# A change to a kernel

A Trainium2 kernel in raw Bass. Each change is traced through the code before it is run; then its result is given, and at the end why.

## The inputs

From the reference program:

~~~python
kernel_name = 'mk_gnn_resnorm_d2_gnn_r64_6af5fe'
~~~

The reference program's inputs, by name, type and shape:

~~~text
x: float32 [512, 128]
src: int32 [16896]
dst: int32 [16896]
edge_type_3: int32 [16896]
edge_weight: float32 [16896]
L0_gnn_conv1_wih: float32 [512, 128]
L0_gnn_conv1_whh: float32 [512, 128]
L0_gnn_conv1_bih: float32 [512]
L0_gnn_conv1_bhh: float32 [512]
L0_gnn_conv1_wl: float32 [128, 128]
L0_gnn_conv1_bl: float32 [128]
L0_gnn_conv1_wr: float32 [128, 128]
L0_gnn_conv2_wih: float32 [512, 128]
L0_gnn_conv2_whh: float32 [512, 128]
L0_gnn_conv2_bih: float32 [512]
L0_gnn_conv2_bhh: float32 [512]
L0_gnn_conv2_wl: float32 [128, 128]
L0_gnn_conv2_bl: float32 [128]
L0_gnn_conv2_wr: float32 [128, 128]
L1_gnn_weight: float32 [3, 128, 128]
~~~

## The kernel

This version passes the check below. Parts that the changes do not touch are left out, as marked.

~~~python
from contextlib import ExitStack
import numpy as np
import concourse.bass as bass
from concourse import mybir
F32 = mybir.dt.float32
F16 = mybir.dt.float16
I32 = mybir.dt.int32
ACT = mybir.ActivationFunctionType
ALU = mybir.AluOpType
P = 128
H_SCALE = 2.0 ** 8
W_SCALE = 2.0 ** 7
G_SCALE = H_SCALE * W_SCALE
X_SCALE = 2.0 ** 4
WX_SCALE = G_SCALE / X_SCALE
EPS = 1e-5
LO = 32
WARM = 18
STEPS = 33
MODES = ("XXP" + "GGGP" * 6 + "G" * 6, "PPP" + "GGGP" * 6 + "G" * 6)
GATE_I, GATE_F, GATE_G, GATE_O = range(4)
BANKS = ((GATE_I, GATE_F), (GATE_G, GATE_O))
def build_program(nc, x, src, rel, turned_x, direct_rows, step_columns, src_cols, rel_cols, dst_cols, norm_cols,
                  bias_columns, bias_rows, turned_wih, turned_whh, turned_lin, bl, rgcn_w, out):
    N, C = x.shape
    E = src.shape[0]
    T = E // N
    NR = rgcn_w.shape[0]
    K = N // P
    G = 4 * C
    HN = N // 2
    DEEP, XDEEP = 5, 2
    def steps_of(modes):
        return [(l, t) for l in range(2) for t in range(T) if MODES[l][t] in modes]
    by_rows, by_x, from_x = steps_of("G"), steps_of("X"), steps_of("XP")
    fetched = steps_of("GX")
    by_pick = steps_of("P")
    PICKED = sorted({t for _, t in by_pick}, key=lambda t: (t < 2, t))
    tabled = [l for l in range(2) if "G" in MODES[l]]
    SLOTS = DEEP * K if by_rows else 12
    def of_x(l, t):
        return MODES[l][t] in "XP"
    def x_turn(l, t):
        return from_x.index((l, t))
    def x_slot(l, t, k):
        return by_x.index((l, t)) % XDEEP * K + k
    def x_fills(l, t):
        return by_x.index((l, t)) // XDEEP + 1
    def row_slot(l, t, k):
        return by_rows.index((l, t)) % DEEP * K + k
    def row_fills(l, t):
        return by_rows.index((l, t)) // DEEP + 1
    TILES = E // P
    NM = 12
    GR = NM // 2
    BLOCKS = TILES // NM + 1
    SIZES = (GR,) + (NM,) * (BLOCKS - 2) + (TILES - GR - NM * (BLOCKS - 2),)
    ENDS = ((0, GR),) + ((0, GR, NM),) * (BLOCKS - 2) + ((0, 4, 6),)
    PE_TILES = (6, 5, 4, 5, 4, 5, 4, 5, 4, 5, 5, 4)
    NPE, NG = max(PE_TILES), max(size - by_pe for size, by_pe in zip(SIZES, PE_TILES))
    FIRST = tuple(sum(SIZES[:c]) for c in range(BLOCKS))
    PE_FIRST = tuple(sum(PE_TILES[:c]) for c in range(BLOCKS + 1))
    PT = PE_FIRST[BLOCKS]
    GT = TILES - PT
    PICK_BLOCKS = (0, 5, 9, BLOCKS)
    PICK_PIECES = (3, 4, 1)
    AHEAD = 4
    UNDER_WAY, EDGES_UNDER_WAY = 3, 2
    assert C == P and len(PE_TILES) == BLOCKS and N == G and NM <= SLOTS and T == STEPS
    assert MODES[1][:2] == "PP" and MODES[0][:2] == "XX" and 2 in PICKED
    gate_table = [nc.dram_tensor(f"gate_table{l}", (N, G), F32, kind="Internal").ap() for l in range(2)]
    msg_table = nc.dram_tensor("msg_table", (N, NR * C), F32, kind="Internal").ap()
    msg_rows = msg_table.rearrange("n (r c) -> (n r) c", c=C)
    code_table = nc.dram_tensor("code_table", (PT, P), F16, kind="Internal").ap()
    with ExitStack() as ctx:
        early, recurrent_only = ctx.enter_context(ExitStack()), ctx.enter_context(ExitStack())
        def sb_early(name, shape, dt):
            return early.enter_context(nc.sbuf_tensor(name, shape, dt))
        def sb_recurrent(name, shape, dt):
            return recurrent_only.enter_context(nc.sbuf_tensor(name, shape, dt))
        def sb(name, shape, dt):
            return ctx.enter_context(nc.sbuf_tensor(name, shape, dt))
        def sem(name):
            return ctx.enter_context(nc.semaphore(name))
        def pair(name):
            return [sem(f"{name}_{h}") for h in range(2)]
        gates = ctx.enter_context(nc.psum_tensor("gates", [P, 2, 2, 2 * HN], F32))
        work = ctx.enter_context(nc.psum_tensor("work", [P, 4, 512], F32))
        gate_bank = [gates[:, b // 2, b % 2, :] for b in range(4)]
        table_bank = [[gate_bank[2], gate_bank[3], work[:, 2, :], work[:, 3, :]],
                      [gate_bank[0], gate_bank[1], gate_bank[2], work[:, 2, :]]]
        row_bank = [work[:, 0, :], work[:, 1, :]]
        sage_bank = [work[:, 2, 0:HN], work[:, 1, 0:HN]]
        x_bank = [gate_bank[3][:, 0:HN], work[:, 3, 0:HN]]
        pick_pair = {(1, 1): (gate_bank[3], work[:, 3, :])}
        sum_bank = [work[:, b, 0:HN] for b in (3, 2)]
        o_bank = [work[:, b, 0:HN] for b in (2, 3)]
        turned_bank = [work[:, b, 0:HN] for b in (1, 0)]
        whhT = [sb_early(f"whhT{l}", [P, G], F32) for l in range(2)]
        lin_in = sb_early("lin_in", [P, 4, C], F32)
        src_direct = sb_early("src_direct", [P, len(PICKED), N], I32)
        bias_in = sb_early("bias_in", [2, 2, G], F32)
        early.close()
        pick_onehot = [sb("pick_onehot0", [P, K, PE_FIRST[PICK_BLOCKS[1]] * P], F16)]
        msg_hi = sb("msg_hi", [P, AHEAD, GR, C], F16)
        wih_hi = [sb_recurrent(f"wih_hi{l}", [P, G], F16) for l in (1, 0)][::-1]
        wih_lo = [sb_recurrent(f"wih_lo{l}", [P, G], F16) for l in range(2)]
        src_onehot = sb_recurrent("src_onehot", [P, len(PICKED), K, N], F16)
        x_hi = sb_recurrent("x_hi", [P, K, C], F16)
        x_lo = sb_recurrent("x_lo", [P, K, C], F16)
        xg_hi = sb_recurrent("xg_hi", [P, 2, N], F16)
        xg_lo = sb_recurrent("xg_lo", [P, 2, N], F16)
        act_g = sb_recurrent("act_g", [P, 2, HN], F32)
        act_if = sb_recurrent("act_if", [P, 2, 2 * HN], F32)
        act_o = sb_recurrent("act_o", [P, 2, HN], F32)
        tanh_c = sb_recurrent("tanh_c", [P, 2, HN], F32)
        prod_ig = sb_recurrent("prod_ig", [P, 2, HN], F32)
        prod_fc = sb_recurrent("prod_fc", [P, 2, HN], F32)
        cell = sb_recurrent("cell", [P, 2, HN], F32)
        recurrent_only.close()
        last_onehot = sb("pick_onehot2", [P, K, (PT - PE_FIRST[PICK_BLOCKS[2]]) * P], F16)
        msg_lo = sb("msg_lo", [P, AHEAD, GR, C], F16)
        edge_rows = sb("edge_rows", [P, 2, NG, C], F32)
        msg_full = sb("msg_full", [P, 2, GR, C], F32)
        table2_sb = sb("table2_sb", [P, K, NR * C], F32)
        picked = sb("picked", [P, 2, NPE * P], F16)
        x2 = sb("x2", [P, K, C], F32)
        yT = sb("yT", [P, N], F32)
        aggT = sb("aggT", [P, N], F32)
        x2_hi = sb("x2_hi", [P, K, C], F16)
        x2_lo = sb("x2_lo", [P, K, C], F16)
        result = sb("result", [P, K, C], F32)
        kept_free = sb("kept_free", [P, 9216 // 4], F32)
        x_nodes = sb("x_nodes", [P, K, C], F32)
        pick_onehot += [sb("pick_onehot1", [P, K, (PE_FIRST[PICK_BLOCKS[2]] - PE_FIRST[PICK_BLOCKS[1]]) * P], F16), last_onehot]
        bias_parts = sb("bias_parts", [P, 2, G], F16)
        bias_in_cols = sb("bias_in_cols", [P, 2, 2, 4], F32)
        bias_cols = sb("bias_cols", [P, 2, 4], F32)
        bl1_col = sb("bl1_col", [P, 1], F32)
        bl2_col = sb("bl2_col", [P, 1], F32)
        bl2_rows = sb("bl2_rows", [P, C], F32)
        rgcn_sb = sb("rgcn_sb", [P, NR, C], F32)
        src_steps = sb("src_steps", [P, T, K], I32)
        src_edges = sb("src_edges", [P, GT], I32)
        rel_edges = sb("rel_edges", [P, GT], I32)
        msg_index = sb("msg_index", [P, GT], I32)
        src_tiles = sb("src_tiles", [PT, P], I32)
        rel_picked = sb("rel_picked", [P, PT], I32)
        norm_scaled = sb("norm_scaled", [P, PT], F32)
        pick_scale = sb("pick_scale", [P, NR, PT], F32)
        code_tiles = sb("code_tiles", [PT, P], F16)
        dst_edges = sb("dst_edges", [P, TILES], I32)
        norm_edges = sb("norm_edges", [P, TILES], F32)
        dst_f = sb("dst_f", [P, TILES], F32)
        ident = sb("ident", [P, P], F32)
        mean_of_rows = sb("mean_of_rows", [P, P], F32)
        ones16 = sb("ones16", [P, P], F16)
        zeros16 = sb("zeros16", [P, 512], F16)
        node_iota_i = sb("node_iota_i", [P, N], I32)
        node_iota = sb("node_iota", [P, N], F16)
        block_iota_i = sb("block_iota_i", [P, K], I32)
        block_iota = sb("block_iota", [P, K], F32)
        xT = sb("xT", [P, N], F32)
        xT_biased = sb("xT_biased", [P, N], F32)
        rgcn_centred = sb("rgcn_centred", [P, NR * C], F32)
        wihT = [sb(f"wihT{l}", [P, G], F32) for l in range(2)]
        whh_hi = [sb(f"whh_hi{l}", [P, G], F16) for l in range(2)]
        whh_lo = [sb(f"whh_lo{l}", [P, G], F16) for l in range(2)]
        linT = sb("linT", [P, 4, C], F32)
        rows = sb("rows", [P, SLOTS, G], F32)
        table_sb = rows[:, 0:K, :]
        h_full = sb("h_full", [P, 2, HN], F32)
        h_hi = sb("h_hi", [P, 2, HN], F16)
        h_lo = sb("h_lo", [P, 2, HN], F16)
        h1T = sb("h1T", [P, N], F32)
        pause = sb("pause", [P, 256], F32)
        stats = sb("stats", [P, K, 6], F32)
        mean_var = sb("mean_var", [P, K, 2], F32)
        eps_col = sb("eps_col", [P, 1], F32)
        std = sb("std", [P, K], F32)
        rstd = sb("rstd", [P, K], F32)
        rgcn_hi = sb("rgcn_hi", [P, NR * C], F16)
        rgcn_lo = sb("rgcn_lo", [P, NR * C], F16)
        dst_onehot = [rows[:, s // 2, s % 2 * (G // 2):(s % 2 + 1) * (G // 2)].bitcast(F16) for s in range(2 * NM)]
        code = sb("code", [P, PT * P], F16)
        x_rows = code[:, 0:XDEEP * K * C * 2].bitcast(F32).rearrange("p (s c) -> p s c", c=C)
        x_loaded = sem("x_loaded")
        wih_loaded = [sem(f"wih_loaded{l}") for l in range(2)]
        whh_loaded = [sem(f"whh_loaded{l}") for l in range(2)]
        bias_loaded = sem("bias_loaded")
        src_loaded = sem("src_loaded")
        cols_loaded = sem("cols_loaded")
        cols_ready = sem("cols_ready")
        lin_loaded = sem("lin_loaded")
        bl_loaded = sem("bl_loaded")
        rgcn_loaded = sem("rgcn_loaded")
        nodes_loaded = sem("nodes_loaded")
        edges_loaded = sem("edges_loaded")
        code_computed = sem("code_computed")
        code_stored = sem("code_stored")
        code_loaded = sem("code_loaded")
        ident_ready = sem("ident_ready")
        eps_ready = sem("eps_ready")
        paused = sem("paused")
        iota_ready = sem("iota_ready")
        edge_ready = sem("edge_ready")
        bias_zeroed = sem("bias_zeroed")
        bias_ready = sem("bias_ready")
        src_rows_loaded = sem("src_rows_loaded")
        onehot_built = sem("onehot_built")
        src_first_loaded = sem("src_first_loaded")
        rows_turned = sem("rows_turned")
        x_hi_ready = sem("x_hi_ready")
        x_lo_ready = sem("x_lo_ready")
        wih_hi_ready = sem("wih_hi_ready")
        wih_lo_ready = sem("wih_lo_ready")
        x_turned = sem("x_turned")
        x_gathered = [sem(f"x_gathered_{part}") for part in ("hi", "lo")]
        xg_hi_ready = sem("xg_hi_ready")
        xg_lo_ready = sem("xg_lo_ready")
        whh_hi_ready = sem("whh_hi_ready")
        whh_lo_ready = sem("whh_lo_ready")
        lin_ready = sem("lin_ready")
        warm_ready = sem("warm_ready")
        projected = sem("projected")
        table_taken = pair("table_taken")
        table_stored = sem("table_stored")
        landed = [sem(f"landed{s}") for s in range(DEEP * K)]
        gates0 = pair("gates0")
        gates1 = pair("gates1")
        gates_o = pair("gates_o")
        if_ready = pair("if_ready")
        g_ready = pair("g_ready")
        o_ready = pair("o_ready")
        ig_ready = pair("ig_ready")
        c_ready = pair("c_ready")
        tanh_ready = pair("tanh_ready")
        h_hi_ready = pair("h_hi_ready")
        h_full_ready = pair("h_full_ready")
        h_lo_ready = pair("h_lo_ready")
        sage_done = sem("sage_done")
        h1T_ready = sem("h1T_ready")
        ln = sem("ln")
        ln_std = sem("ln_std")
        x2_ready = sem("x2_ready")
        residual_ready = sem("residual_ready")
        mean_ready = sem("mean_ready")
        centred_ready = sem("centred_ready")
        turned_sum_done = sem("turned_sum_done")
        yT_ready = pair("yT_ready")
        msg_projected = sem("msg_projected")
        msg_taken = pair("msg_taken")
        msg_stored = sem("msg_stored")
        x2_hi_ready = sem("x2_hi_ready")
        x2_lo_ready = sem("x2_lo_ready")
        rgcn_hi_ready = sem("rgcn_hi_ready")
        rgcn_lo_ready = sem("rgcn_lo_ready")
        scales_ready = sem("scales_ready")
        x2_picked = sem("x2_picked")
        picked_taken = sem("picked_taken")
        multiplied = sem("multiplied")
        first_relation = sem("first_relation")
        second_relation = sem("second_relation")
        relations_added = sem("relations_added")
        edge_rows_in = [[sem(f"edge_rows_in{b}_{n}") for n in range(NG)] for b in range(2)]
        pick_onehot_ready = sem("pick_onehot_ready")
        msg_free = sem("msg_free")
        rows_taken = sem("rows_taken")
        msg_hi_ready = sem("msg_hi_ready")
        msg_lo_ready = sem("msg_lo_ready")
        onehot_ready = sem("onehot_ready")
        aggT_ready = sem("aggT_ready")
        agg_turned = sem("agg_turned")
        result_ready = sem("result_ready")
        result_stored = sem("result_stored")
        def tiles_of(c):
            return [(True, n) for n in range(PE_TILES[c])] + [(False, n) for n in range(SIZES[c] - PE_TILES[c])]
        def pool_first(c):
            return FIRST[c] - PE_FIRST[c]
        def edge_column(c, m):
            by_pe, n = tiles_of(c)[m]
            column = PE_FIRST[c] + n if by_pe else PT + pool_first(c) + n
            return slice(column, column + 1)
        def slot_fills(c, n):
            return sum(SIZES[b] - PE_TILES[b] > n for b in range(c % 2, c + 1, 2))
        def pick_region(c):
            region = sum(c >= b for b in PICK_BLOCKS[1:])
            return region, PE_FIRST[c] - PE_FIRST[PICK_BLOCKS[region]]
        def pick_parts(c):
            half = (PE_TILES[c] + 1) // 2
            return (0, half), (half, PE_TILES[c])
        product_bank = [gate_bank[0], gate_bank[1], work[:, 0, :], work[:, 2, :], work[:, 3, :], gate_bank[2]]
        def product_banks(c):
            return product_bank if c + 1 < BLOCKS else [*product_bank[:3], gate_bank[2]]
        def relation(c, n, r):
            return product_banks(c)[n][:, r * C:(r + 1) * C]
        def groups():
            return [(k, *group) for k, group in enumerate((c, first, end) for c, ends in enumerate(ENDS)
                                                          for first, end in zip(ends, ends[1:]))]
        def apart(t):
            return 3 <= t < T - 1
        def gate_place(t, h, gate):
            if gate == GATE_O and apart(t):
                return o_bank[h]
            b, q = divmod(sum(BANKS, ()).index(gate), 2)
            return gates[:, h, b, q * HN:(q + 1) * HN]
        def steps_apart(l, t):
            return sum(apart(u) for u in range(T)) * l + sum(apart(u) for u in range(t + 1))
        def table_owner(k):
            return 0 if k in (0, 3) else 1
        def picked_to(l, t, part):
            return pick_pair.get((l, t), (work[:, 0, :], work[:, 1, :]))[part]
        def landing(l, t, k):
            turn = fetched.index((l, t))
            return landed[turn % DEEP * K + k], 16 * (turn // DEEP + 1)
        def steps_done(l, t):
            return l * T + t + 1
        def store_half(engine, h):
            engine.wait_ge(result_ready, 2 * (h + 1))
            engine.dma_start(out[h * HN:(h + 1) * HN, :].rearrange("(k p) c -> p k c", p=P),
                             result[:, 2 * h:2 * (h + 1), :]).then_inc(result_stored, 16)
        block = ctx.enter_context(nc.Block())
        @block.sync
        def _(sp):
            def store_chunk(l, k):
                sp.wait_ge(table_taken[table_owner(k)], tabled.index(l) * (K // 2) + k // 2 + 1)
                sp.dma_start(gate_table[l][k * P:(k + 1) * P, :], table_sb[:, k, :]).then_inc(table_stored, 16)
            def load_rows(e):
                if e > 0:
                    sp.wait_ge(src_rows_loaded, 16 * e)
                sp.dma_start(src_direct[:, e, :], direct_rows[e, :].partition_broadcast(P)).then_inc(src_rows_loaded, 16)
            def behind_step(t):
                sp.wait_ge(h_full_ready[0], t + 1)
            sp.dma_start(src_steps[:, 0:2, :], step_columns[:, 0:2, :]).then_inc(src_first_loaded, 16)
            if tabled:
                sp.dma_start(bias_in[:, :, :], bias_rows).then_inc(bias_loaded, 16)
            sp.dma_start(bias_in_cols[:, :, :, :], bias_columns).then_inc(cols_loaded, 16)
            sp.dma_start(whhT[0][:, :], turned_whh[0]).then_inc(whh_loaded[0], 16)
            sp.dma_start(src_steps[:, 2:, :], step_columns[:, 2:, :]).then_inc(src_loaded, 16)
            load_rows(0)
            if 0 in tabled:
                for k in range(K):
                    store_chunk(0, k)
                sp.wait_ge(table_stored, 16 * K)
            else:
                sp.wait_ge(rows_turned, 4)
                sp.dma_start(xT[:, :], turned_x).then_inc(x_loaded, 16)
            load_rows(1)
            behind_step(1)
            sp.dma_start(src_tiles[:, :], src[0:PT * P].rearrange("(t p) -> t p", p=P)).then_inc(edges_loaded, 16)
            sp.dma_start(rel_picked[:, :], rel_cols[:, 0:PT]).then_inc(edges_loaded, 16)
            sp.dma_start(src_edges[:, :], src_cols[:, PT:]).then_inc(edges_loaded, 16)
            behind_step(2)
            sp.dma_start(rel_edges[:, :], rel_cols[:, PT:]).then_inc(edges_loaded, 16)
            sp.dma_start(dst_edges[:, :], dst_cols).then_inc(edges_loaded, 16)
            sp.dma_start(norm_edges[:, :], norm_cols).then_inc(edges_loaded, 16)
            behind_step(3)
            sp.dma_start(lin_in[:, :, :], turned_lin).then_inc(lin_loaded, 16)
            behind_step(4)
            load_rows(2)
            sp.wait_ge(code_computed, 1)
            sp.dma_start(code_table, code_tiles[:, :]).then_inc(code_stored, 16)
            behind_step(5)
            sp.dma_start(bl1_col[:, :], bl[0].rearrange("(p a) -> p a", a=1)).then_inc(bl_loaded, 16)
            sp.dma_start(bl2_col[:, :], bl[1].rearrange("(p a) -> p a", a=1)).then_inc(bl_loaded, 16)
            sp.dma_start(bl2_rows[:, :], bl[1].partition_broadcast(P)).then_inc(bl_loaded, 16)
            behind_step(6)
            sp.dma_start(wihT[1][:, :], turned_wih[1]).then_inc(wih_loaded[1], 16)
            behind_step(7)
            sp.dma_start(whhT[1][:, :], turned_whh[1]).then_inc(whh_loaded[1], 16)
            behind_step(8)
            load_rows(3)
            behind_step(9)
            sp.dma_start(rgcn_sb[:, :, :], rgcn_w.rearrange("r i o -> i r o")).then_inc(rgcn_loaded, 16)
            sp.wait_ge(code_stored, 16)
            for c in range(BLOCKS):
                behind_step(10 + 2 * c if c < 10 else 20 + c)
                if c in (1, 3, 5, 7, 8):
                    load_rows((1, 3, 5, 7, 8).index(c) + 4)
                sp.dma_start(code[:, PE_FIRST[c] * P:PE_FIRST[c + 1] * P],
                             code_table[PE_FIRST[c]:PE_FIRST[c + 1], :].rearrange("t p -> (t p)").partition_broadcast(P)
                             ).then_inc(code_loaded, 16)
            if 1 in tabled:
                for k in range(K):
                    store_chunk(1, k)
            for k in range(K):
                sp.wait_ge(msg_taken[k % 2], k // 2 + 1)
                sp.dma_start(msg_table[k * P:(k + 1) * P, :], table2_sb[:, k, :]).then_inc(msg_stored, 16)
            store_half(sp, 0)
            sp.wait_ge(result_stored, 32)
        @block.gpsimd
        def _(pool):
            pool.memset(ident[:, :], 0.0).then_inc(ident_ready, 1)
            pool.wait_ge(ident_ready, 1)
            pool.affine_select(out=ident[:, :], in_=ident[:, :], compare_op=ALU.not_equal, fill=1.0, base=0,
                               pattern=[[-1, P]], channel_multiplier=1).then_inc(ident_ready, 1)
            pool.iota(node_iota_i[:, :], pattern=[[1, N]], base=0, channel_multiplier=0).then_inc(iota_ready, 1)
            pool.iota(block_iota_i[:, :], pattern=[[P, K]], base=0, channel_multiplier=1).then_inc(iota_ready, 1)
            pool.wait_ge(iota_ready, 2)
            pool.tensor_copy(block_iota[:, :], block_iota_i[:, :]).then_inc(iota_ready, 1)
            pool.memset(eps_col[:, :], EPS).then_inc(eps_ready, 1)
            pool.wait_ge(src_first_loaded, 16)
            issued = [(l, t, k) for l, t in fetched for k in range(K)]
            for l, t in fetched:
                if (l, t) == (0, 2):
                    pool.wait_ge(src_loaded, 16)
                by_x_row = MODES[l][t] == "X"
                if by_x_row:
                    turn = by_x.index((l, t))
                    if turn >= XDEEP:
                        pool.wait_ge(rows_turned, 2 * (turn - XDEEP + 1))
                else:
                    turn = by_rows.index((l, t))
                    if turn == 0 or by_rows[turn - 1][0] != l:
                        pool.wait_ge(table_stored, 16 * K * (tabled.index(l) + 1))
                    if turn >= DEEP:
                        pool.wait_ge(gates1[1], steps_done(*by_rows[turn - DEEP]))
                for k in range(K):
                    at = issued.index((l, t, k))
                    if not by_x_row and at >= UNDER_WAY:
                        pool.wait_ge(*landing(*issued[at - UNDER_WAY]))
                    target, table = ((x_rows[:, x_slot(l, t, k), :], x) if by_x_row
                                     else (rows[:, row_slot(l, t, k), :], gate_table[l]))
                    if not by_x_row:
                        pool.memset(pause[:, :], 0.0).then_inc(paused, 1)
                        pool.wait_ge(paused, by_rows.index((l, t)) * K + k + 1)
                    pool.indirect_dma_start(target, None, table, bass.IndirectOffsetOnAxis(src_steps[:, t, k:k + 1], axis=0)
                                            ).then_inc(landing(l, t, k)[0], 16)
            pool.wait_ge(edge_ready, 2)
            pool.wait_ge(msg_stored, 16 * K)
            asked = [(c, n) for c in range(BLOCKS) for n in range(SIZES[c] - PE_TILES[c])]
            for c in range(BLOCKS):
                for n in range(SIZES[c] - PE_TILES[c]):
                    if c >= 3:
                        pool.wait_ge(rows_taken, pool_first(c - 2) + min(n + 1, SIZES[c - 2] - PE_TILES[c - 2]))
                    if pool_first(c) + n >= EDGES_UNDER_WAY:
                        landed, tile = asked[pool_first(c) + n - EDGES_UNDER_WAY]
                        pool.wait_ge(edge_rows_in[landed % 2][tile], 16 * slot_fills(landed, tile))
                    pool.indirect_dma_start(
                        edge_rows[:, c % 2, n, :], None, msg_rows,
                        bass.IndirectOffsetOnAxis(msg_index[:, pool_first(c) + n:pool_first(c) + n + 1], axis=0)
                        ).then_inc(edge_rows_in[c % 2][n], 16)
        @block.scalar
        def _(act):
            act.dma_start(wihT[0][:, :], turned_wih[0]).then_inc(wih_loaded[0], 16)
            if 0 in tabled:
                act.dma_start(xT[:, :], turned_x).then_inc(x_loaded, 16)
            act.dma_start(x_nodes[:, :, :], x.rearrange("(k p) c -> p k c", p=P)).then_inc(nodes_loaded, 16)
            act.preload_act_table(ACT.Sigmoid)
            def high_of_wih(l):
                act.wait_ge(wih_loaded[l], 16)
                act.activation(wih_hi[l][:, :], wihT[l][:, :], ACT.Copy, scale=WX_SCALE).then_inc(wih_hi_ready, 1)
            def high_of_x(half, nodes):
                act.activation(x_hi[:, half, :].rearrange("p k c -> p (k c)"), nodes, ACT.Copy, scale=X_SCALE
                               ).then_inc(x_hi_ready, 1)
            def take_x(l, t):
                i = x_turn(l, t)
                if MODES[l][t] == "X":
                    act.wait_ge(rows_turned, 2 * (by_x.index((l, t)) + 1))
                    act.activation(xg_hi[:, i % 2, :], row_bank[i % 2], ACT.Copy, scale=X_SCALE).then_inc(xg_hi_ready, 2)
                else:
                    act.wait_ge(x_gathered[0], by_pick.index((l, t)) + 1)
                    act.activation(xg_hi[:, i % 2, :], picked_to(l, t, 0), ACT.Copy).then_inc(xg_hi_ready, 2)
            def take_half(h):
                act.wait_ge(rows_turned, h + 1)
                act.activation(xg_hi[:, 0, h * HN:(h + 1) * HN], row_bank[h][:, 0:HN], ACT.Copy,
                               scale=X_SCALE).then_inc(xg_hi_ready, 1)
            def table_part(l, k):
                act.wait_ge(projected, tabled.index(l) * K + k + 1)
                act.activation(table_sb[:, k, :], table_bank[l][k], ACT.Copy, scale=G_SCALE).then_inc(table_taken[0], 1)
            high_of_wih(0)
            if 0 in tabled:
                table_part(0, 0)
            act.wait_ge(nodes_loaded, 16)
            high_of_x(slice(0, K), x_nodes[:, :, :].rearrange("p k c -> p (k c)"))
            act.wait_ge(whh_loaded[0], 16)
            act.activation(whh_hi[0][:, :], whhT[0][:, :], ACT.Copy, scale=W_SCALE).then_inc(whh_hi_ready, 1)
            if 0 in tabled:
                table_part(0, 3)
            take_half(0)
            take_half(1)
            def tanh_of_cell(h, counted):
                act.wait_ge(c_ready[h], counted)
                act.activation(tanh_c[:, h, :], cell[:, h, :], ACT.Tanh).then_inc(tanh_ready[h], 1)
            def high_of_h(h, counted):
                act.wait_ge(h_full_ready[h], counted)
                act.activation(h_hi[:, h, :], h_full[:, h, :], ACT.Copy).then_inc(h_hi_ready[h], 1)
            def gates_i_f(h, counted):
                act.wait_ge(gates0[h], counted)
                act.activation(act_if[:, h, :], gates[:, h, 0, :], ACT.Sigmoid, scale=1 / G_SCALE).then_inc(if_ready[h], 1)
            def biased_i_f(l, h, counted, wanted):
                act.wait_ge(gates0[h], counted)
                for gate in wanted:
                    ins = act.activation(act_if[:, h, gate * HN:(gate + 1) * HN], gates[:, h, 0, gate * HN:(gate + 1) * HN],
                                         ACT.Sigmoid, scale=1 / G_SCALE, bias=bias_cols[:, l, gate:gate + 1])
                ins.then_inc(if_ready[h], 1)
            def gate_g(h, counted, bias):
                act.wait_ge(gates1[h], counted)
                act.activation(act_g[:, h, :], gates[:, h, 1, 0:HN], ACT.Tanh, scale=1 / G_SCALE, bias=bias
                               ).then_inc(g_ready[h], 1)
            def gate_o(l, t, h, bias):
                if apart(t):
                    act.wait_ge(gates_o[h], steps_apart(l, t))
                act.activation(act_o[:, h, :], gate_place(t, h, GATE_O), ACT.Sigmoid, scale=1 / G_SCALE, bias=bias
                               ).then_inc(o_ready[h], 1)
            act.wait_ge(cols_ready, 1)
            for l in range(2):
                for t in range(T):
                    now = l * T + t + 1
                    bias_g, bias_o = ([bias_cols[:, l, gate:gate + 1] if of_x(l, t) else 0.0 for h in range(2)]
                                      for gate in (GATE_G, GATE_O))
                    if 0 < t < T - 1 and of_x(l, t + 1):
                        take_x(l, t + 1)
                    if l == 0 and 6 <= t < 10:
                        act.wait_ge(lin_loaded, 16)
                        act.activation(linT[:, t - 6, :], lin_in[:, t - 6, :], ACT.Copy,
                                       scale=(1 / H_SCALE, 1.0)[t % 2]).then_inc(lin_ready, 1)
                    if l == 0 and t == 12:
                        high_of_wih(1)
                    if l == 1 and t == 2:
                        act.activation(rgcn_hi[:, :], rgcn_sb[:, :, :].rearrange("p r c -> p (r c)"), ACT.Copy,
                                       scale=W_SCALE).then_inc(rgcn_hi_ready, 1)
                    def i_f(h):
                        if of_x(l, t):
                            biased_i_f(l, h, now, (GATE_I, GATE_F) if t > 0 else (GATE_I,))
                        else:
                            gates_i_f(h, now)
                    i_f(0)
                    gate_g(0, now, bias_g[0])
                    gate_o(l, t, 0, bias_o[0])
                    if t == 0:
                        tanh_of_cell(0, now)
                        if l == 0:
                            i_f(1)
                            high_of_h(0, now)
                        else:
                            high_of_h(0, now)
                            i_f(1)
                        gate_g(1, now, bias_g[1])
                        if l == 0:
                            take_x(0, 1)
                        gate_o(l, t, 1, bias_o[1])
                    else:
                        i_f(1)
                        gate_g(1, now, bias_g[1])
                        tanh_of_cell(0, now)
                        gate_o(l, t, 1, bias_o[1])
                        if t + 1 < T:
                            high_of_h(0, now)
                    tanh_of_cell(1, now)
                def sage_relu(h):
                    act.wait_ge(sage_done, h + 1)
                    act.activation(h1T[:, h * HN:(h + 1) * HN], sage_bank[h], ACT.Relu,
                                   bias=bl1_col[:, :]).then_inc(h1T_ready, 1)
                if l == 0:
                    act.wait_ge(bl_loaded, 48)
                    sage_relu(0)
                    sage_relu(1)
                    for h in range(2):
                        act.wait_ge(x_turned, h + 1)
                        high_of_x(slice(2 * h, 2 * h + 2), x_bank[h])
                    if 1 in tabled:
                        if 0 in tabled:
                            act.wait_ge(table_stored, 16 * K)
                        table_part(1, 0)
                        table_part(1, 3)
                    take_x(1, 0)
                    take_x(1, 1)
            act.preload_act_table(ACT.Sqrt)
            act.wait_ge(tanh_ready[1], 2 * T)
            act.wait_ge(turned_sum_done, 1)
            act.activation(yT[:, 0:HN], turned_bank[0], ACT.Copy).then_inc(yT_ready[0], 1)
            def norm_std(counted):
                act.wait_ge(ln, counted)
                act.activation(std[:, :], mean_var[:, :, 1], ACT.Sqrt, bias=eps_col[:, :]).then_inc(ln_std, 1)
            act.wait_ge(eps_ready, 1)
            norm_std(2 * K)
            def take_table(k):
                act.wait_ge(msg_projected, k + 1)
                act.activation(table2_sb[:, k, :], gate_bank[k][:, 0:NR * C], ACT.Copy, scale=rstd[:, k:k + 1]
                               ).then_inc(msg_taken[0], 1)
            def high_of_x2(half):
                act.wait_ge(x2_ready, 2 * half + 2)
                act.activation(x2_hi[:, 2 * half:2 * half + 2, :].rearrange("p k c -> p (k c)"),
                               x2[:, 2 * half:2 * half + 2, :].rearrange("p k c -> p (k c)"), ACT.Copy, scale=X_SCALE
                               ).then_inc(x2_hi_ready, 1)
            act.wait_ge(ln, 2 * K + 1)
            take_table(0)
            high_of_x2(0)
            high_of_x2(1)
            take_table(2)
            def take_picked(c):
                for h, (first, end) in enumerate(pick_parts(c)):
                    banks = work[:, 2 * h:2 * h + 2, :] if c == 0 else gates[:, h, :, :]
                    act.wait_ge(x2_picked, 2 * c + h + 1)
                    act.activation(picked[:, :, first * P:end * P], banks[:, :, 0:(end - first) * P], ACT.Copy
                                   ).then_inc(picked_taken, 1)
            act.wait_ge(scales_ready, NR + 1)
            take_picked(0)
            for k, c, first, end in groups():
# ... lines 601 to 616 left out
                last_by_pe, last = tiles[-1]
                if not last_by_pe:
                    act.wait_ge(rows_taken, pool_first(c) + last + 1)
                if first == 0:
# ... lines 621 to 634 left out
        def _(dve):
            def high_of_whh(l):
                dve.wait_ge(whh_loaded[l], 16)
                dve.tensor_scalar(whh_hi[l][:, :], whhT[l][:, :], W_SCALE, None,
                                  op0=ALU.mult).then_inc(whh_hi_ready, 1)
            def low_of_wih(l):
                dve.wait_ge(wih_hi_ready, l + 1)
                dve.scalar_tensor_tensor(wih_lo[l][:, :], wihT[l][:, :], WX_SCALE, wih_hi[l][:, :],
                                         op0=ALU.mult, op1=ALU.subtract).then_inc(wih_lo_ready, 1)
            def low_of_x(half, nodes, counted):
                dve.wait_ge(x_hi_ready, counted)
                dve.scalar_tensor_tensor(x_lo[:, half, :].rearrange("p k c -> p (k c)"), nodes, X_SCALE,
                                         x_hi[:, half, :].rearrange("p k c -> p (k c)"),
                                         op0=ALU.mult, op1=ALU.subtract).then_inc(x_lo_ready, 1)
            def low_of_whh(l):
                dve.wait_ge(whh_hi_ready, l + 1)
                dve.scalar_tensor_tensor(whh_lo[l][:, :], whhT[l][:, :], W_SCALE, whh_hi[l][:, :],
                                         op0=ALU.mult, op1=ALU.subtract).then_inc(whh_lo_ready, 1)
            def take_x(l, t):
                i = x_turn(l, t)
                if MODES[l][t] == "X":
                    dve.wait_ge(xg_hi_ready, 2 * (i + 1))
                    dve.scalar_tensor_tensor(xg_lo[:, i % 2, :], row_bank[i % 2], X_SCALE, xg_hi[:, i % 2, :],
                                             op0=ALU.mult, op1=ALU.subtract).then_inc(xg_lo_ready, 2)
                else:
                    dve.wait_ge(x_gathered[1], by_pick.index((l, t)) + 1)
                    dve.tensor_copy(xg_lo[:, i % 2, :], picked_to(l, t, 1)).then_inc(xg_lo_ready, 2)
            def take_half(h):
                dve.wait_ge(xg_hi_ready, h + 1)
                dve.scalar_tensor_tensor(xg_lo[:, 0, h * HN:(h + 1) * HN], row_bank[h][:, 0:HN], X_SCALE,
                                         xg_hi[:, 0, h * HN:(h + 1) * HN], op0=ALU.mult, op1=ALU.subtract
                                         ).then_inc(xg_lo_ready, 1)
            def build_onehot(e, blocks):
                dve.wait_ge(iota_ready, 3)
                dve.wait_ge(src_rows_loaded, 16 * (e + 1))
                for b in blocks:
                    ins = dve.tensor_scalar(src_onehot[:, e, b, :], src_direct[:, e, :], block_iota[:, b:b + 1], None,
                                            op0=ALU.is_equal)
                    if b == K - 1:
                        ins.then_inc(onehot_built, 1)
            def high_of_bias(l):
                dve.wait_ge(bias_zeroed, 1)
                dve.wait_ge(bias_loaded, 16)
                dve.tensor_copy(bias_parts[0:2, l, :], bias_in[:, l, :]).then_inc(bias_ready, 1)
            def low_of_bias(l):
                dve.wait_ge(bias_ready, 2 * tabled.index(l) + 1)
                dve.tensor_tensor(bias_parts[LO:LO + 2, l, :], bias_in[:, l, :], bias_parts[0:2, l, :],
                                  ALU.subtract).then_inc(bias_ready, 1)
# ... lines 683 to 691 left out
            def table_part(l, k):
                dve.wait_ge(projected, tabled.index(l) * K + k + 1)
                dve.tensor_scalar(table_sb[:, k, :], table_bank[l][k], G_SCALE, None, op0=ALU.mult).then_inc(table_taken[1], 1)
            dve.wait_ge(cols_loaded, 16)
# ... lines 696 to 706 left out
            def build_pick(region, n):
                piece, b = divmod(n, K)
                base, tiles = PE_FIRST[PICK_BLOCKS[region]], PE_FIRST[PICK_BLOCKS[region + 1]] - PE_FIRST[PICK_BLOCKS[region]]
                first, end = (q * tiles // PICK_PIECES[region] for q in (piece, piece + 1))
                dve.tensor_scalar(pick_onehot[region][:, b, first * P:end * P], code[:, (base + first) * P:(base + end) * P],
                                  block_iota[:, b:b + 1], None, op0=ALU.is_equal).then_inc(pick_onehot_ready, 1)
            def centre_weights():
                dve.wait_ge(mean_ready, 1)
                dve.tensor_tensor(rgcn_centred[:, :], rgcn_sb[:, :, :].rearrange("p r c -> p (r c)"),
                                  work[:, 0, 0:NR * C], ALU.subtract).then_inc(centred_ready, 1)
            def new_h(h, counted):
                dve.wait_ge(tanh_ready[h], counted)
                dve.scalar_tensor_tensor(h_full[:, h, :], act_o[:, h, :], H_SCALE, tanh_c[:, h, :],
                                         op0=ALU.mult, op1=ALU.mult).then_inc(h_full_ready[h], 1)
            def high_of_h(h, counted):
                dve.wait_ge(tanh_ready[h], counted)
                dve.scalar_tensor_tensor(h_hi[:, h, :], act_o[:, h, :], H_SCALE, tanh_c[:, h, :],
                                         op0=ALU.mult, op1=ALU.mult).then_inc(h_hi_ready[h], 1)
            def low_of_h(h, counted):
                dve.wait_ge(h_hi_ready[h], counted)
                if h == 1:
                    dve.wait_ge(h_full_ready[h], counted + (counted - 1) // (T - 1))
                dve.tensor_tensor(h_lo[:, h, :], h_full[:, h, :], h_hi[:, h, :], ALU.subtract
                                  ).then_inc(h_lo_ready[h], 1)
            def first_cell(h):
                dve.wait_ge(g_ready[h], l * T + 1)
                dve.tensor_tensor(cell[:, h, :], act_if[:, h, 0:HN], act_g[:, h, :], ALU.mult).then_inc(c_ready[h], 1)
            def build_picks(blocks):
                if l == 1:
                    for b in blocks:
                        build_pick(0, b)
            def products(h, now):
                dve.wait_ge(if_ready[h], now)
                dve.tensor_tensor(prod_fc[:, h, :], act_if[:, h, HN:], cell[:, h, :], ALU.mult)
                dve.wait_ge(g_ready[h], now)
                dve.tensor_tensor(prod_ig[:, h, :], act_if[:, h, 0:HN], act_g[:, h, :], ALU.mult
                                  ).then_inc(ig_ready[h], 1)
            def new_cell(h, step):
                dve.wait_ge(ig_ready[h], step)
                dve.tensor_tensor(cell[:, h, :], prod_ig[:, h, :], prod_fc[:, h, :], ALU.add
                                  ).then_inc(c_ready[h], 1)
# ... lines 748 to 761 left out
            def beside_first_layer(t):
# ... lines 763 to 783 left out
                elif t in (19, 20, 22, 32):
                    dve.wait_ge(nodes_loaded, 16)
                    k = (19, 20, 22, 32).index(t)
                    dve.tensor_tensor(x_nodes[:, k, :], x_nodes[:, k, :], bl2_rows[:, :], ALU.add
                                      ).then_inc(residual_ready, 1)
# ... lines 789 to 806 left out
            for l in range(2):
# ... lines 808 to 819 left out
                for t in range(1, T):
                    now, step = l * T + t + 1, l * (T - 1) + t
                    spare = [s for s in range(8, T) if s != 12]
                    if l == 1 and t in spare[:K * PICK_PIECES[1]]:
                        build_pick(1, spare.index(t))
                    if l == 0:
                        beside_first_layer(t)
# ... lines 827 to 849 left out
            def link(ins):
                steps[0] += 1
                ins.then_inc(ln, 1)
            def count_stats(chunks):
                for k in chunks:
                    link(dve.bn_stats(stats[:, k, :], summed(k)))
            def aggregate(chunks, counted):
                for n, k in enumerate(chunks):
                    dve.wait_ge(ln, counted + n + 1)
                    link(dve.bn_aggr(mean_var[:, k, :], stats[:, k, :]))
            def deviation(which):
                dve.wait_ge(ln_std, which + 1)
                link(dve.reciprocal(rstd[:, :], std[:, :]))
                dve.wait_ge(ln, steps[0])
            def summed(k):
                return sum_bank[k // 2][:, k % 2 * P:(k % 2 + 1) * P]
            def normalise(dest, ready, chunks=range(K)):
                for k in chunks:
                    dve.tensor_scalar(dest[:, k, :], summed(k), mean_var[:, k, 0:1], rstd[:, k:k + 1],
                                      op0=ALU.subtract, op1=ALU.mult).then_inc(ready, 1)
# ... lines 870 to 877 left out
            def take_table(k):
                dve.wait_ge(msg_projected, k + 1)
                dve.tensor_scalar(table2_sb[:, k, :], gate_bank[k][:, 0:NR * C], rstd[:, k:k + 1], None,
                                  op0=ALU.mult).then_inc(msg_taken[1], 1)
# ... lines 882 to 890 left out
            def build_dst(k, c, first, end, wanted=slice(None)):
                if k >= AHEAD:
                    dve.wait_ge(msg_free, k - AHEAD + 1)
                for m in range(first, end)[wanted]:
                    dve.tensor_scalar(dst_onehot[k % AHEAD * GR + m - first], node_iota[:, :], dst_f[:, edge_column(c, m)], None,
                                      op0=ALU.is_equal).then_inc(onehot_ready, 1)
# ... lines 897 to 907 left out
            def relations_of(c):
                return ([(0, 1)] + [add for n in range(1, PE_TILES[c]) for add in ((n, 1), (n - 1, 2))]
                        + [(PE_TILES[c] - 1, 2)])
            def build_behind_copies(c, k):
                gathered = GR - PE_TILES[c]
                for m in range(groups()[k][3] - groups()[k][2]):
                    dve.wait_ge(rows_taken, pool_first(c) + gathered + m + 1)
                    build_dst(*groups()[k], slice(m, m + 1))
# ... lines 916 to 944 left out
        def _(pe):
            def add_bias(l, k, first=False, last=False):
                return pe.matmul(table_bank[l][k], ones16[:, :], bias_parts[:, l, :], start=first, stop=last,
                                 skip_group_check=True)
            def project(l, inT, k, first=False, last=False):
                return pe.matmul(table_bank[l][k], inT[:, k * P:(k + 1) * P], wihT[l][:, :], start=first, stop=last,
                                 skip_group_check=True)
            def keep_warm(bank, n):
                for _ in range(n):
                    pe.matmul(bank, zeros16[:, 0:P], zeros16[:, :], start=True, stop=True)
            pe.wait_ge(warm_ready, 1)
            keep_warm(work[:, 0, :], WARM)
            def gather_x(l, t):
                e = PICKED.index(t)
                pe.wait_ge(onehot_built, e + 1)
                for part, x_part in enumerate((x_hi, x_lo)):
# ... lines 961 to 965 left out
            def turn_rows(l, t):
                bank = row_bank[x_turn(l, t) % 2]
                for k in range(K):
                    pe.wait_ge(*landing(l, t, k))
                    to = row_bank[k // 2][:, k % 2 * P:(k % 2 + 1) * P] if (l, t) == (0, 0) else bank[:, k * P:(k + 1) * P]
                    mm = pe.transpose(to, x_rows[:, x_slot(l, t, k), :], ident[:, :])
                    if k % 2 == 1:
                        mm.then_inc(rows_turned, 1)
            def opens_bank(t, gate):
                return gate in (GATE_I, GATE_G) or (gate == GATE_O and apart(t))
            def gathered_part(l, t, h, wanted, last=False, opens=True):
                i = x_turn(l, t)
                for gate in wanted:
                    for n, (w, x_part) in enumerate(((wih_hi, xg_hi), (wih_lo, xg_hi), (wih_hi, xg_lo))):
                        mm = pe.matmul(gate_place(t, h, gate), w[l][:, gate * P:(gate + 1) * P],
                                       x_part[:, i % 2, h * HN:(h + 1) * HN], start=(opens and opens_bank(t, gate) and n == 0),
                                       stop=(last and gate == wanted[-1] and n == 2), skip_group_check=True)
                return mm
            def gathered_taken(l, t):
                pe.wait_ge(xg_hi_ready, 2 * (x_turn(l, t) + 1))
                pe.wait_ge(xg_lo_ready, 2 * (x_turn(l, t) + 1))
# ... lines 987 to 1016 left out
            for l in range(2):
                hi, lo = whh_hi[l], whh_lo[l]
                def input_part(t, h, wanted):
                    for gate in wanted:
                        for k in range(2):
                            pe.matmul(gate_place(t, h, gate)[:, k * P:(k + 1) * P],
                                      rows[:, row_slot(l, t, 2 * h + k), gate * P:(gate + 1) * P], ident[:, :], is_transpose=True,
                                      start=(opens_bank(t, gate) and k == 0), stop=False, skip_group_check=True)
                def products(t, h, wanted, weights, state, last=False, opens=False):
                    for gate in wanted:
                        for n, w in enumerate(weights):
                            mm = pe.matmul(gate_place(t, h, gate), w[:, gate * P:(gate + 1) * P],
                                           state[:, h, :], start=(opens and opens_bank(t, gate) and n == 0),
                                           stop=last and gate == wanted[-1], skip_group_check=True)
                    return mm
# ... lines 1032 to 1044 left out
                def picked_first(t, h):
                    gathered_taken(l, t)
                    pe.wait_ge(if_ready[h], l * T + t)
                    gathered_part(l, t, h, BANKS[0])
                def picked_second(t, h):
                    pe.wait_ge(g_ready[h], l * T + t)
                    pe.wait_ge(o_ready[h], l * T + t)
                    gathered_part(l, t, h, BANKS[1])
                def gathered_first(t, h):
                    for k in (2 * h, 2 * h + 1):
                        pe.wait_ge(*landing(l, t, k))
                    pe.wait_ge(if_ready[h], l * T + t)
                    input_part(t, h, BANKS[0])
# ... lines 1058 to 1067 left out
                for t in range(1, T):
# ... lines 1069 to 1071 left out
                    input_second(t, 0)
                    if t + 1 < T and MODES[l][t + 1] == "X":
                        turn_rows(l, t + 1)
                    elif t + 1 < T and MODES[l][t + 1] == "P":
                        gather_x(l, t + 1)
                    input_first(t, 1)
                    if not of_x(l, t):
                        input_second(t, 1)
                    recurrent(t, 0, l * (T - 1) + t)
# ... lines 1081 to 1083 left out
                def linear_turned(h):
                    pe.matmul(turned_bank[h], linT[:, 3, :], h1T[:, h * HN:(h + 1) * HN], start=(h == 1), stop=False,
                              skip_group_check=True)
                def sage_node_major(h):
                    pe.wait_ge(h_full_ready[h], T * (l + 1))
                    for k in range(2):
                        mm = pe.matmul(sum_bank[h][:, k * P:(k + 1) * P], h_full[:, h, k * P:(k + 1) * P],
                                       linT[:, 2, :], start=False, stop=(k == 1), skip_group_check=True)
                    mm.then_inc(sage_done, 1)
                def sage_turned_sum(h):
                    pe.matmul(turned_bank[h], linT[:, 2, :], h_full[:, h, :], start=False, stop=True,
                              skip_group_check=True).then_inc(turned_sum_done, 1)
                def sage_turned(h):
                    pe.wait_ge(h_full_ready[h], T * (l + 1))
                    pe.matmul(sage_bank[h], linT[:, 0, :], h_full[:, h, :], start=False, stop=True,
                              skip_group_check=True).then_inc(sage_done, 1)
# ... lines 1100 to 1117 left out
                    def turn_x(h):
                        for n in range(2):
                            k = 2 * h + n
                            mm = pe.transpose(x_bank[h][:, n * P:(n + 1) * P], h1T[:, k * P:(k + 1) * P], ident[:, :])
                        mm.then_inc(x_turned, 1)
# ... lines 1123 to 1156 left out
            def pick_bank(c, h, part):
                return work[:, 2 * h + part, :] if c == 0 else gates[:, h, part, :]
# ... lines 1159 to 1190 left out
            def add_residual(h):
                pe.wait_ge(relations_added, PE_FIRST[BLOCKS - 1])
                for k in range(2):
                    pe.matmul(sum_bank[h][:, k * P:(k + 1) * P], ident[:, :], x2[:, 2 * h + k, :], start=(k == 0),
                              stop=False, skip_group_check=True)
            def add_messages(k, count, part):
                for m in range(count):
                    mm = pe.matmul(work[:, 1, :], part[:, k % AHEAD, m, :], dst_onehot[k % AHEAD * GR + m], start=False, stop=False,
                                   skip_group_check=True)
                return mm
# ... lines 1201 to 1226 left out
_LSTM = ["wih", "whh", "bih", "bhh", "wl", "bl", "wr"]
_INS = (["x", "src", "dst", "edge_type_3", "edge_weight"]
        + [f"L0_gnn_conv{l}_{w}" for l in (1, 2) for w in _LSTM] + ["L1_gnn_weight"])
def lay_out(arrays):
# ... lines 1231 to 1236 left out
    steps = arrays["in_src"].reshape(n, -1)
    laid["direct_rows"] = steps.T[sorted({t for m in MODES for t, c in enumerate(m) if c == "P"}, key=lambda t: (t < 2, t))]
    laid["step_columns"] = steps.reshape(n // P, P, -1).transpose(1, 2, 0)
    biases = [[arrays[f"in_L0_gnn_conv{l}_{w}"].reshape(4, P) for w in ("bih", "bhh")] for l in (1, 2)]
# ... lines 1241 to 1245 left out
def kernel(**inputs):
# ... lines 1247 to 1250 left out
    for name in _INS:
        a = np.ascontiguousarray(inputs[name])
        arrays[f"in_{name}"] = a
        aps[name] = nc.dram_tensor(f"in_{name}", a.shape, mybir.dt.from_np(a.dtype), kind="ExternalInput").ap()
    out = nc.dram_tensor("out", inputs["x"].shape, F32, kind="ExternalOutput").ap()
    laid = lay_out(arrays)
    for name, a in laid.items():
        arrays[name] = a
        aps[name] = nc.dram_tensor(name, a.shape, mybir.dt.from_np(a.dtype), kind="ExternalInput").ap()
# ... lines 1260 to 1268 left out
~~~

## The check

Each version is built for the chip and then run in the instruction-level simulator with its race detector on. The run must end, and the outputs must be finite and agree with the reference within bounds. A version can fail by a data race, a semaphore race, a deadlock, NaN or inf, wrong values, a read of memory that it has not written, or a refusal by the build. The simulator fills memory that was never written with NaN and refuses most reads of bytes that still belong to an earlier tile.

## Change 1, to the kernel above

~~~diff
--- before.py
+++ after.py
@@ -65,7 +65,7 @@
     PICK_BLOCKS = (0, 5, 9, BLOCKS)
     PICK_PIECES = (3, 4, 1)
     AHEAD = 4
-    UNDER_WAY, EDGES_UNDER_WAY = 3, 2
+    EDGES_UNDER_WAY = 2
     assert C == P and len(PE_TILES) == BLOCKS and N == G and NM <= SLOTS and T == STEPS
     assert MODES[1][:2] == "PP" and MODES[0][:2] == "XX" and 2 in PICKED
     gate_table = [nc.dram_tensor(f"gate_table{l}", (N, G), F32, kind="Internal").ap() for l in range(2)]
@@ -400,7 +400,6 @@
             pool.tensor_copy(block_iota[:, :], block_iota_i[:, :]).then_inc(iota_ready, 1)
             pool.memset(eps_col[:, :], EPS).then_inc(eps_ready, 1)
             pool.wait_ge(src_first_loaded, 16)
-            issued = [(l, t, k) for l, t in fetched for k in range(K)]
             for l, t in fetched:
                 if (l, t) == (0, 2):
                     pool.wait_ge(src_loaded, 16)
@@ -416,9 +415,6 @@
                     if turn >= DEEP:
                         pool.wait_ge(gates1[1], steps_done(*by_rows[turn - DEEP]))
                 for k in range(K):
-                    at = issued.index((l, t, k))
-                    if not by_x_row and at >= UNDER_WAY:
-                        pool.wait_ge(*landing(*issued[at - UNDER_WAY]))
                     target, table = ((x_rows[:, x_slot(l, t, k), :], x) if by_x_row
                                      else (rows[:, row_slot(l, t, k), :], gate_table[l]))
                     if not by_x_row:
~~~

### Trace

1. Hunks.
- Constants: `UNDER_WAY` goes; `EDGES_UNDER_WAY = 2` stays.
- Pool setup: the list `issued` goes.
- Pool gather loop: `at` and `pool.wait_ge(*landing(*issued[at - UNDER_WAY]))` go. Touched: the issue times of the gathers into `rows`, and the 20 `landed` semaphores. No shape, bank or index changes.

2. Names. `issued` and `at` were read only in the removed lines; the edge loop uses its own `asked` with `EDGES_UNDER_WAY`. Its local `landed` is unpacked inside the Pool function, so it is local there, while `landing` reads the outer list. No undefined name results.

3. What the wait gave. `fetched` begins (0,0), (0,1), (0,3), (0,4), (0,5), (0,7), (0,8), (0,9). Row gathers start at position 8, so the old wait first named position 5, (0,1,1), then 6 and 7, then row gathers. At position 20, (0,7,0), it named 17, (0,5,1). It bounded gathers in flight to three. Positions 0 to 4 were never named by it.

4. Can a gather overwrite a row slot still being read? `row_slot` uses `by_rows.index % 5 * 4 + k`. Turns 0 to 4 fill slots 0 to 19, each once. Turn 5, (0,9), refills slots 0 to 3 after `pool.wait_ge(gates1[1], steps_done(*by_rows[turn - DEEP]))`, value 4, the step (0,3). A middle trip: turn 6, (0,11), waits for 5, the step (0,4). The last turn waits for the step five row turns earlier. That is the slot's previous reader, and the PE waited on `landing` in `gathered_first` for k = 2h, 2h+1 before reading. Both the write-after-write and write-after-read cases close on the kept `gates1[1]` wait.

5. Slots 0 to 3 are also `table_sb`. Turn 0 of each layer keeps `pool.wait_ge(table_stored, 16 * K * (tabled.index(l) + 1))`: 64, then 128. So the stores have finished reading those slots and the `gate_table` rows are present before the first gather. This closes for both layers.

6. Do consumers still know their data has landed? PE waits `landing(l, t, k)` with value `16 * (turn // DEEP + 1)`. This never relied on the Pool wait. Index loads are covered by `src_first_loaded` and `src_loaded`.

7. Can two gathers on one semaphore be in flight? Fetched turn is row turn plus 2. For row turn 5 the fetched turn is 7, semaphores 8 to 11, last used by fetched turn 2, (0,3), exactly the step named by the gate wait. Every later turn matches, since layer 1 has no X step. Those reuses close.

8. Row turns 3 and 4 are left: (0,7,k) reuses `landed[0..3]` of (0,0,k), (0,8,k) reuses `landed[4..7]` of (0,1,k), and neither has a gate wait. Could the PE wait for 16 be filled by a mix? The Trainium skill's DMA page warns that two DMAs in flight sharing one semaphore can let a wait pass early, so this matters. The removed wait covered only (0,1,1) to (0,1,3) by name; positions 0 to 4, `landed[0..4]`, had no such named wait. What remains is that all these gathers go on the Pool queue, and by that page SWDGE posts from all 16 engines with strongly ordered increments. It gives no FIFO promise for whole transfers. The first eight gathers are issued at the start, whereas (0,7,0) comes after the full table is projected, taken and stored, and after twelve gathers and thirteen pauses. An overlap would need the X gather to outlast that chain. The PE lines placing `turn_rows(0, 0)` are left out. This stays a residual risk, mainly newly exposed on `landed[5..7]`.

9. Pauses. `paused` still rises by 1 per row gather and is awaited at `by_rows.index * K + k + 1`, so the count stays exact and the memsets stay serial.

10. Outstanding descriptors. After the table, up to 20 gathers may be in flight, 128 rows of 2 KiB each. At 16 bytes per read and per write descriptor, that is about 20 * 128 * 32 = 81920 bytes, below a carveout of 16 KiB in each of 32 ring partitions. No overflow follows.

11. Later uses. The edge gathers wait for `edge_ready` and `msg_stored`; `dst_onehot` reuses `rows` after PE work whose gathers were all awaited. Removing a wait adds no cycle, so no deadlock appears.

12. Forecast: it passes. The riskiest access is the refilling of `rows` and its semaphores, closed by the `gates1[1]` wait from turn 5 on. The only open doubt is a semaphore race on the reuse by (0,7) and (0,8), which the old wait closed by name for only three of eight semaphores.

Verdict before the run: it passes the check (chance of passing: 69 in 100).

### Result

The version failed with a semaphore race.

~~~text
SemaphoreRace: Pool (I-253) increments semaphore 145:landed0 from 16 to 32 and is not ordered after PE (I-5625)'s wait for it >= 16, which can be met by Pool (I-166) (incremented it to 16) and also by this update: on hardware the wait may pass after either.
~~~

## Trying a fix

Step 8 found this: Pool I-253 is the (0,7,0) gather taking `landed0` (semaphore 145) from 16 to 32, I-166 the (0,0,0) gather, and PE I-5625 the wait for 16 in `turn_rows`. Both (0,7) and (0,8) need ordering behind the PE's waits; `rows_turned` supplies it.

~~~diff
--- before.py
+++ after.py
@@ -415,4 +415,7 @@
                     if turn >= DEEP:
                         pool.wait_ge(gates1[1], steps_done(*by_rows[turn - DEEP]))
+                    place = fetched.index((l, t))
+                    if place >= DEEP and fetched[place - DEEP] in by_x:
+                        pool.wait_ge(rows_turned, 2 * (by_x.index(fetched[place - DEEP]) + 1))
                 for k in range(K):
                     target, table = ((x_rows[:, x_slot(l, t, k), :], x) if by_x_row
~~~

Gathers of (0,7) now follow `rows_turned` 2 and those of (0,8) follow 4, so all eight PE waits on `landed[0..7]` come first; `gates1[1]` covers later reuses. Only the PE raises that count, to 4 in total, and `take_x(0, 1)` already needs 4, so a deadlock is unlikely. The remaining risk is another ordering that the removed wait gave through left-out lines, or a limit on outstanding gathers. Chance of passing: 88 in 100.

The patched version passed the check.

The run confirms that ordering (0,7) and (0,8) through `rows_turned` clears the race; the patched version was not run on a chip. This cures the fault. "Both (0,7) and (0,8) need ordering behind the PE's waits" is too strict: ordering behind the counted increments would do. The calls of `turn_rows` for (0,0) and (0,1) and the increments of `gates1` stand in left-out lines, so the total of 4, the judgement on deadlock and the cover of later reuses rest on those lines and on the passing run. Given up is any overlap of the gathers of (0,7) with the transposes of (0,0), and of those of (0,8) with the transposes of (0,1); the bound of three stays removed. The run did not test the two waits separately.

## Why change 1 failed

By the Trainium skill's DMA page, all 16 engines post for a SWDGE DMA, each after its earlier writes. A later increment is safe when ordered after the wait, or after the increments it counted. Before the change, the wait for (0,5,1) gave the second order. On a chip, a mixed sum could release the PE before all x rows landed; how often it would strike here is not run.

The trace in hindsight. Step 8 reached the right place, then let it go on duration: "An overlap would need the X gather to outlast that chain." A long chain of other work is no order. The printed Pool code showed no wait on (0,0,0)'s completion between its issue and (0,7,0), and with no other order of the two in its place, the rule cited in that very step made this a fault.

Step 6 says of the PE's waits on `landing`: "This never relied on the Pool wait." That is false for the X rows. In the kernel before the change, the Pool wait was what kept (0,7) and (0,8) from incrementing the same semaphores too early. The patched version puts `rows_turned` in its place.

Step 6 also says that `src_loaded` covers the index loads, which is false in the printed code. The Pool waits for it only under `if (l, t) == (0, 2):`, and (0,2) has mode P, so `fetched` never holds it and that wait is never made. What precedes the row gathers is the `table_stored` wait, for stores that SP issues behind that load. The change leaves this as it was, and it played no part in the failure.

Steps 8 and 12 count correctly that the removed wait named three of the eight semaphores, but they take that for the whole of its protection. The strongly ordered increments that step 8 mentions carry further: the full count of (0,5,1) on all 16 engines implies that every earlier gather on them had incremented. By that order the old wait protected all eight, and its removal exposed all eight, not "mainly" `landed[5..7]`. Step 7 is right for the turns it covers, and its count is what isolates (0,7) and (0,8). Step 12 ranked the semaphore race as an open doubt under a pass, though step 8 had found nothing that closes it.

To carry over. When a throttle wait between DMAs is removed, list every reuse of a completion semaphore where a wait names the earlier DMA's count, and name what still orders that DMA's full count, or the wait for that count, before the later issue. Intervening work of any length does not replace that order.
